# A change to a kernel

A Trainium2 kernel in Tile for eight cores. Each change is traced through the code before it is run; then its result is given, and at the end why.

## The inputs

From the reference program:

~~~python
kernel_name = 'mk_prb_d1_jaxref_r4_e6328b'
~~~

The reference program's inputs, by name, type and shape, before any split over the cores:

~~~text
L0_attn_x: bfloat16 [2, 2048, 256]
L0_attn_W_in: bfloat16 [256, 1024]
L0_attn_conv_w: bfloat16 [4, 1, 512]
L0_attn_conv_b: bfloat16 [512]
L0_attn_W_x: bfloat16 [512, 96]
L0_attn_W_dt: bfloat16 [64, 512]
L0_attn_b_dt: bfloat16 [512]
L0_attn_A_log: bfloat16 [512, 16]
L0_attn_D: bfloat16 [512]
L0_attn_W_out: bfloat16 [512, 256]
L0_ffn_gate_w: bfloat16 [15, 256]
L0_ffn_fc1_w: bfloat16 [15, 512, 256]
L0_ffn_fc1_b: bfloat16 [15, 512]
L0_ffn_geglu_mult: bfloat16 [15, 256]
L0_ffn_fc2_w: bfloat16 [15, 256, 256]
L0_ffn_fc2_b: bfloat16 [15, 256]
L0_ffn_s_fc1_w: bfloat16 [1024, 256]
L0_ffn_s_fc1_b: bfloat16 [1024]
L0_ffn_s_geglu_mult: bfloat16 [512]
L0_ffn_s_fc2_w: bfloat16 [256, 512]
L0_ffn_s_fc2_b: bfloat16 [256]
~~~

## The kernel

This version passes the check below.

~~~python
from contextlib import ExitStack
import numpy as np
import concourse.bass as bass
from concourse import mybir
BF = mybir.dt.bfloat16
F32 = mybir.dt.float32
ACT = mybir.ActivationFunctionType
ALU = mybir.AluOpType
ENG = mybir.EngineType
GROUPS = [list(range(8))]
ALL8 = ("core_a", "core_b", "hbm")
E = 15
NS = 16
def input_shard_spec():
    return {
        "L0_attn_A_log": (("core_b", "hbm"), None),
        "L0_ffn_fc1_w": (None, ("core_b", "hbm"), None),
        "L0_ffn_fc2_w": (None, ("core_b", "hbm"), None),
        "L0_ffn_s_fc1_w": (ALL8, None),
        "L0_ffn_s_fc2_w": (ALL8, None),
    }
def kernel(tc, ins, outs):
    nc = tc.nc
    with ExitStack() as ctx:
        ctx.enter_context(tc.manual_schedule(engines={ENG.PE, ENG.Activation, ENG.DVE, ENG.Pool, ENG.SP}))
        body(tc, nc, ins, outs, ctx)
def body(tc, nc, ins, outs, ctx):
    x = ins["L0_attn_x"]
    out = outs[0]
    const = ctx.enter_context(tc.sbuf_pool(name="const", bufs=1))
    dram = ctx.enter_context(tc.tile_pool(name="dram", bufs=1, space=bass.MemoryType.DRAM))
    accp = ctx.enter_context(tc.psum_pool(name="accp", bufs=1))
    psp = ctx.enter_context(tc.psum_pool(name="psp", bufs=4))
    yps = ctx.enter_context(tc.psum_pool(name="yps", bufs=2))
    ffp = ctx.enter_context(tc.sbuf_pool(name="ffp", bufs=3))
    cbp = ctx.enter_context(tc.sbuf_pool(name="cbp", bufs=4))
    fctx = ExitStack()
    front = fctx.enter_context(tc.sbuf_pool(name="front", bufs=1))
    def ps(shape, dt, name):
        return psp.tile(shape, dt, name=name, tag="ps")
    def ps2(shape, dt, name):
        return yps.tile(shape, dt, name=name, tag="py")
    win = front.tile([128, 2, 512], BF, name="win")
    win2 = const.tile([128, 2, 512], BF, name="win2")
    s1r = front.tile([128, 256], BF, name="s1r")
    s2r = front.tile([32, 512], BF, name="s2r")
    gw = front.tile([15, 256], BF, name="gw")
    wx = front.tile([128, 4, 96], BF, name="wx")
    nc.sync.dma_start(out=s1r[:], in_=ins["L0_ffn_s_fc1_w"][:, :])
    nc.scalar.dma_start(out=gw[:], in_=ins["L0_ffn_gate_w"][:, :])
    ident = const.tile([128, 128], BF, name="ident")
    nc.gpsimd.memset(ident[:], 0.0)
    nc.gpsimd.affine_select(out=ident[:], in_=ident[:], compare_op=ALU.not_equal, fill=1.0,
                            base=0, pattern=[[-1, 128]], channel_multiplier=1)
    v1 = front.tile([56, 128], BF, name="v1")
    nc.gpsimd.dma_start(out=v1[0:16, :], in_=ins["L0_attn_conv_w"].rearrange("k o (m p) -> (k o m) p", p=128))
    nc.gpsimd.dma_start(out=v1[16:20, :], in_=ins["L0_attn_conv_b"].rearrange("(m p) -> m p", p=128))
    pid = nc.partition_id()
    q = pid % 4
    b = pid // 4
    xt = const.tile([128, 4, 256], BF, name="xt")
    xv = x.rearrange("b (c q p) d -> q b c p d", c=4, q=4)
    nc.sync.dma_start(out=xt[:], in_=xv[bass.ds(q, 1), bass.ds(b, 1)].rearrange("q b c p d -> p (q b c) d"))
    xh = front.tile([12, 256], BF, name="xh")
    xrows = x.rearrange("b t d -> (b t) d")
    r0 = b * 2048 + q * 128
    for c in range(4):
        rr = bass.ds((r0 + 4093) % 4096, 3) if c == 0 else bass.ds(r0 + (c * 512 - 3), 3)
        (nc.scalar if c < 2 else nc.gpsimd).dma_start(out=xh[3 * c:3 * c + 3, :], in_=xrows[rr, :])
    tab = np.ones((8, 12, 1), np.float32)
    tab[0, 0:3] = 0.0
    tab[4, 0:3] = 0.0
    masks = nc.inline_tensor(tab, name="halo_masks")
    hm = front.tile([12, 1], F32, name="hm")
    nc.scalar.dma_start(out=hm[:], in_=masks[bass.ds(pid, 1)].rearrange("a p o -> (a p) o"))
    nc.gpsimd.dma_start(out=v1[40:56, :], in_=ins["L0_ffn_geglu_mult"][bass.ds(b * 7, 8)].rearrange("e (m p) -> (e m) p", p=128))
    nc.gpsimd.dma_start(out=v1[20:24, :], in_=ins["L0_attn_b_dt"].rearrange("(m p) -> m p", p=128))
    nc.gpsimd.dma_start(out=v1[24:28, :], in_=ins["L0_attn_D"].rearrange("(m p) -> m p", p=128))
    nc.gpsimd.dma_start(out=v1[28:36, :], in_=ins["L0_ffn_s_fc1_b"].rearrange("(m p) -> m p", p=128))
    nc.gpsimd.dma_start(out=v1[36:40, :], in_=ins["L0_ffn_s_geglu_mult"].rearrange("(m p) -> m p", p=128))
    fc1r = front.tile([128, 8, 256], BF, name="fc1r")
    fc2r = front.tile([128, 4, 256], BF, name="fc2r")
    f1 = ins["L0_ffn_fc1_w"]
    f2 = ins["L0_ffn_fc2_w"]
    def load_half(hf):
        nc.sync.dma_start(out=fc1r[:, 4 * hf:4 * hf + 4, :], in_=f1[bass.ds(b * 7 + 4 * hf, 4)].rearrange("e r d -> r e d"))
        nc.sync.dma_start(out=fc2r[:, 2 * hf:2 * hf + 2, :],
                          in_=f2[bass.ds(b * 7 + 4 * hf, 4)].rearrange("e d f -> (e d) f").rearrange("(i p) f -> p i f", p=128))
    winv = ins["L0_attn_W_in"].rearrange("(k p) n -> p k n", p=128)
    nc.sync.dma_start(out=win[:], in_=winv[:, :, 0:512])
    nc.sync.dma_start(out=s2r[:], in_=ins["L0_ffn_s_fc2_w"][:, :])
    load_half(0)
    nc.sync.dma_start(out=wx[:], in_=ins["L0_attn_W_x"].rearrange("(m p) n -> p m n", p=128))
    wdt = front.tile([64, 512], BF, name="wdt")
    nc.sync.dma_start(out=wdt[:], in_=ins["L0_attn_W_dt"][:, :])
    alog = front.tile([128, NS], BF, name="alog")
    nc.sync.dma_start(out=alog[:], in_=ins["L0_attn_A_log"][:, :])
    v2 = front.tile([60, 128], BF, name="v2")
    nc.sync.dma_start(out=v2[:], in_=ins["L0_ffn_fc1_b"].rearrange("e (m p) -> (e m) p", p=128))
    wout = const.tile([128, 4, 256], BF, name="wout")
    nc.sync.dma_start(out=wout[:], in_=ins["L0_attn_W_out"].rearrange("(m p) n -> p m n", p=128))
    load_half(1)
    nc.sync.dma_start(out=win2[:], in_=winv[:, :, 512:1024])
    b2 = const.tile([16, 256], BF, name="b2")
    nc.sync.dma_start(out=b2[0:15, :], in_=ins["L0_ffn_fc2_b"][:, :])
    nc.sync.dma_start(out=b2[15:16, :], in_=ins["L0_ffn_s_fc2_b"].rearrange("(o n) -> o n", o=1))
    st = front.tile([128, 5, 6], F32, name="st")
    mv = front.tile([128, 5, 2], F32, name="mv")
    rstd = front.tile([128, 4], F32, name="rstd")
    rsth = front.tile([12, 1], F32, name="rsth")
    xn = front.tile([128, 4, 256], BF, name="xn")
    xnh = front.tile([12, 256], BF, name="xnh")
    comb = const.tile([128, 4, 16], BF, name="comb")
    nc.vector.memset(comb[:, :, 15:16], 1.0)
    for c in range(4):
        nc.vector.bn_stats(out=st[:, c, :], in_=xt[:, c, :])
    for c in range(4):
        nc.vector.bn_aggr(out=mv[:, c, :], in_=st[:, c, :])
    nc.vector.tensor_scalar(out=rstd[:], in0=mv[:, 0:4, 1], scalar1=1e-5, scalar2=None, op0=ALU.add)
    nc.scalar.activation(out=rstd[:], in_=rstd[:], func=ACT.Sqrt)
    nc.vector.bn_stats(out=st[0:12, 4, :], in_=xh[:])
    nc.vector.reciprocal(out=rstd[:], in_=rstd[:])
    for c in range(4):
        nc.vector.tensor_scalar(out=xn[:, c, :], in0=xt[:, c, :], scalar1=mv[:, c, 0:1], scalar2=rstd[:, c:c + 1],
                                op0=ALU.subtract, op1=ALU.mult)
        if c == 0:
            nc.vector.bn_aggr(out=mv[0:12, 4, :], in_=st[0:12, 4, :])
        elif c == 1:
            nc.vector.tensor_scalar(out=rsth[:], in0=mv[0:12, 4, 1:2], scalar1=1e-5, scalar2=None, op0=ALU.add)
            nc.scalar.activation(out=rsth[:], in_=rsth[:], func=ACT.Sqrt)
    nc.vector.reciprocal(out=rsth[:], in_=rsth[:])
    nc.vector.tensor_tensor(out=rsth[:], in0=rsth[:], in1=hm[:], op=ALU.mult)
    nc.vector.tensor_scalar(out=xnh[:], in0=xh[:], scalar1=mv[0:12, 4, 0:1], scalar2=rsth[:],
                            op0=ALU.subtract, op1=ALU.mult)
    stage = [const.tile([128, 1152 if i == 0 else 768], BF, name="stage%d" % i) for i in range(4)]
    wag = [const.tile([128, 8, 1152 if i == 0 else 768], BF, name="wag%d" % i) for i in range(4)]
    vt = const.tile([128, 56], F32, name="vt")
    mult = vt[:, 40:56].rearrange("p (e k) -> p k e", k=2)
    pss = ps([128, 384], BF, "pss")
    for k in range(2):
        nc.tensor.transpose(pss[:, k * 128:(k + 1) * 128], s1r[:, k * 128:(k + 1) * 128], ident[:])
    pg = ps2([128, 2, 16], BF, "pg")
    for k in range(2):
        nc.tensor.transpose(pg[:, k, 0:15], gw[:, k * 128:(k + 1) * 128], ident[0:15, 0:15])
    gT = front.tile([128, 2, 15], BF, name="gT")
    nc.scalar.copy(out=gT[:], in_=pg[:, :, 0:15])
    def piece_transposes(i):
        pp = (ps if i == 0 else ps2)([128, 768], BF, "pp")
        for k in range(2):
            for e in range(2):
                o = (k * 2 + e) * 128
                nc.tensor.transpose(pp[:, o:o + 128], fc1r[:, 2 * i + e, k * 128:(k + 1) * 128], ident[:])
        for k in range(2):
            nc.tensor.transpose(pp[:, 512 + k * 128:640 + k * 128], fc2r[:, i, k * 128:(k + 1) * 128], ident[:])
        return pp
    def piece_store(i, pp):
        off = 384 if i == 0 else 0
        if i == 0:
            nc.scalar.copy(out=stage[i][:, off:off + 512], in_=pp[:, 0:512])
        else:
            nc.vector.tensor_copy(out=stage[i][:, off:off + 512], in_=pp[:, 0:512])
        nc.vector.tensor_tensor(out=stage[i][:, off + 512:off + 768].rearrange("p (k e f) -> p k e f", k=2, e=2),
                                in0=pp[:, 512:768].rearrange("p (k e f) -> p k e f", k=2, e=2),
                                in1=mult[:, :, 2 * i:2 * i + 2].unsqueeze(3).to_broadcast([128, 2, 2, 64]), op=ALU.mult)
    xnT = const.tile([128, 2, 4, 131], BF, name="xnT")
    pt = ps([128, 2, 4, 128], BF, "pt")
    for c in range(4):
        for k in range(2):
            nc.tensor.transpose(pt[:, k, c, :], xn[:, c, k * 128:(k + 1) * 128], ident[:])
    ph = ps2([128, 2, 4, 3], BF, "ph")
    for k in range(2):
        nc.tensor.transpose(ph[:, k, :, :].rearrange("p c t -> p (c t)"), xnh[:, k * 128:(k + 1) * 128], ident[0:12, 0:12])
    pv1 = ps2([128, 56], BF, "pv1")
    nc.tensor.transpose(pv1[:], v1[:], ident[0:56, 0:56])
    nc.scalar.copy(out=xnT[:, 1, :, 3:131], in_=pt[:, 1])
    nc.vector.tensor_copy(out=xnT[:, 0, :, 3:131], in_=pt[:, 0])
    nc.vector.tensor_copy(out=xnT[:, :, :, 0:3], in_=ph[:])
    nc.vector.tensor_copy(out=vt[:], in_=pv1[:])
    diag = front.tile([128, 16, 128], BF, name="diag")
    xs = front.tile([128, 4, 4, 131], BF, name="xs")
    u = const.tile([128, 4, 512], BF, name="u")
    sres = const.tile([128, 4, 512], BF, name="sres")
    ex0 = front.tile([128, 1, 2, 4, 2, 128], BF, name="ex0")
    ex1 = const.tile([128, 3, 2, 4, 2, 128], BF, name="ex1")
    for m in range(4):
        for k in range(4):
            i = k * 4 + m
            (nc.vector if m == 0 else nc.gpsimd).tensor_scalar(out=diag[:, i, :], in0=ident[:], scalar1=vt[:, i:i + 1],
                                                              scalar2=None, op0=ALU.mult)
    plg = ps2([128, 4, 16], F32, "plg")
    for m in range(4):
        for hh in range(2):
            pi = ps([128, 2, 131], F32, "pi")
            for k in range(2):
                nc.tensor.matmul(pi[:], win[:, k, m * 128:(m + 1) * 128], xnT[:, k, 2 * hh:2 * hh + 2, :],
                                 start=(k == 0), stop=(k == 1))
            if hh == 0:
                nc.scalar.copy(out=xs[:, m, 0:2, :], in_=pi[:])
            else:
                nc.vector.tensor_copy(out=xs[:, m, 2:4, :], in_=pi[:])
        if m == 0:
            for k in range(4):
                nc.tensor.transpose(pss[:, 256 + k * 32:288 + k * 32], s2r[:, k * 128:(k + 1) * 128], ident[0:32, 0:32])
            nc.scalar.copy(out=stage[0][:, 0:256], in_=pss[:, 0:256])
            nc.vector.tensor_tensor(out=stage[0][:, 256:384].rearrange("p (k f) -> p k f", k=4),
                                    in0=pss[:, 256:384].rearrange("p (k f) -> p k f", k=4),
                                    in1=vt[:, 36:40].unsqueeze(2).to_broadcast([128, 4, 32]), op=ALU.mult)
    pp0 = piece_transposes(0)
    piece_store(0, pp0)
    for c in range(4):
        for k in range(2):
            nc.tensor.matmul(plg[:, c, 0:15], xnT[:, k, c, 3:131], gT[:, k, :], start=(k == 0), stop=(k == 1))
    cc0 = tc.collective(replica_groups=GROUPS, shared_outs=[wag[0][:]], sems=1)
    with cc0 as cc:
        inc = cc.remote_dma_broadcast_einops(wag[0][:], stage[0][:], remote_sem=cc.sems[0], repeat="R p f -> S p R f")
        cc.wait_inc(cc.sems[0], inc, acquire=[wag[0][:]])
    bcd = dram.tile([32, 4, 8, 128], BF, name="bcd")
    cbd = dram.tile([16, 512], BF, name="cbd")
    ogd = dram.tile([8, 128, 3, 256], BF, name="ogd")
    rx1 = dram.tile([128, 3, 8, 2, 128], BF, name="rx1")
    yrd = [dram.tile([128, 8, 128], BF, name="yrd%d" % c) for c in range(3)]
    rx0 = const.tile([128, 8, 2, 128], BF, name="rx0")
    yr3 = const.tile([128, 8, 128], BF, name="yr3")
    og = const.tile([128, 8, 256], BF, name="og")
    cc = ctx.enter_context(tc.collective(
        replica_groups=GROUPS, sems=12,
        shared_outs=[bcd[:], rx0[:], rx1[:], ogd[:], og[:], yr3[:]] + [t[:] for t in wag[1:]] + [t[:] for t in yrd]))
    sem_ids = iter(range(12))
    def send(dst, src, **pattern):
        sem = cc.sems[next(sem_ids)]
        inc = cc.remote_dma_broadcast_einops(dst, src, remote_sem=sem, **pattern)
        cc.wait_inc(sem, inc, acquire=[dst])
    def send_weights(i):
        send(wag[i][:], stage[i][:], repeat="R p f -> S p R f")
    lg = const.tile([128, 4, 15], F32, name="lg")
    t8 = const.tile([128, 4, 8], F32, name="t8")
    nm = const.tile([128, 4], F32, name="nm")
    el = const.tile([128, 4, 15], F32, name="el")
    se = const.tile([128, 4], F32, name="se")
    den = const.tile([128, 4], F32, name="den")
    combf = const.tile([128, 4, 15], F32, name="combf")
    negA = const.tile([128, NS], F32, name="negA")
    px = ps2([96, 512], F32, "px")
    for m in range(4):
        pc = ps([128, 4, 128], F32, "pc")
        for k in range(4):
            nc.tensor.matmul(pc[:], diag[:, k * 4 + m, :], xs[:, m, :, k:k + 128], start=(k == 0), stop=(k == 3))
        nc.scalar.activation(out=u[:, m, :], in_=pc[:].rearrange("p c t -> p (c t)"), func=ACT.Silu, bias=vt[:, 16 + m:17 + m])
        if m >= 2:
            nc.tensor.matmul(px[:], wx[:, m - 2, :], u[:, m - 2, :], start=(m == 2), stop=False)
    for m in range(2, 4):
        nc.tensor.matmul(px[:], wx[:, m, :], u[:, m, :], start=False, stop=(m == 3))
    nc.vector.tensor_copy(out=lg[:], in_=plg[:, :, 0:15])
    for c in range(4):
        nc.vector.max(out=t8[:, c, :], in_=lg[:, c, :])
    nc.vector.tensor_scalar(out=nm[:], in0=t8[:, :, 0], scalar1=-1.0, scalar2=None, op0=ALU.mult)
    xdbl = front.tile([96, 512], BF, name="xdbl")
    nc.vector.tensor_copy(out=xdbl[0:64], in_=px[0:64])
    nc.vector.tensor_copy(out=xdbl[64:96], in_=px[64:96])
    send(bcd[:], xdbl[64:96, :].rearrange("n (c i) -> n c i", c=4), repeat="R n c i -> S n c R i")
    pp1 = piece_transposes(1)
    piece_store(1, pp1)
    pds = []
    for m in range(4):
        pd = ps([128, 512], F32, "pd")
        nc.tensor.matmul(pd[:], wdt[:, m * 128:(m + 1) * 128], xdbl[0:64, :], start=True, stop=True)
        pds.append(pd)
    for lo, hi in ((0, 1), (1, 4)):
        for m in range(4):
            nc.scalar.activation(out=(ex1 if lo else ex0)[:, :, 0, m, 0, :], in_=pds[m][:, lo * 128:hi * 128].rearrange("p (c i) -> p c i", i=128),
                                 func=ACT.Softplus, bias=vt[:, 20 + m:21 + m])
    uv = u[:].rearrange("p m (c i) -> p c m i", c=4)
    def finish_ex(c):
        e = ex0[:, 0] if c == 0 else ex1[:, c - 1]
        nc.vector.tensor_tensor(out=e[:, 0, :, 1, :], in0=e[:, 0, :, 0, :], in1=uv[:, c], op=ALU.mult)
        nc.vector.tensor_copy(out=e[:, 1], in_=e[:, 0])
    finish_ex(0)
    send(rx0[:], ex0[:, 0].rearrange("p b m a i -> p (b m) a i"), rearrange="R p S a i -> S p R a i")
    pp2 = piece_transposes(2)
    piece_store(2, pp2)
    for c in range(1, 4):
        finish_ex(c)
    pp3 = piece_transposes(3)
    piece_store(3, pp3)
    pv2 = ps2([128, 60], BF, "pv2")
    nc.tensor.transpose(pv2[:], v2[:], ident[0:60, 0:60])
    fb = const.tile([128, 60], F32, name="fb")
    nc.vector.tensor_copy(out=fb[:], in_=pv2[:])
    wod = const.tile([128, 4, 256], BF, name="wod")
    for m in range(4):
        nc.gpsimd.tensor_scalar(out=wod[:, m, :], in0=wout[:, m, :], scalar1=vt[:, 24 + m:25 + m], scalar2=None, op0=ALU.mult)
    nc.scalar.activation(out=negA[:], in_=alog[:], func=ACT.Exp)
    nc.vector.tensor_scalar(out=negA[:], in0=negA[:], scalar1=-1.0, scalar2=None, op0=ALU.mult)
    for c in range(4):
        nc.scalar.activation(out=el[:, c, :], in_=lg[:, c, :], func=ACT.Exp, bias=nm[:, c:c + 1], accum_out=se[:, c:c + 1])
    acc = accp.tile([128, 4, 256], F32, name="acc")
    def routing():
        for c in range(4):
            nc.vector.scalar_tensor_tensor(out=combf[:, c, :], in0=lg[:, c, :], scalar=t8[:, c, 2:3], in1=el[:, c, :],
                                           op0=ALU.is_ge, op1=ALU.mult, accum_out=den[:, c:c + 1])
        nc.vector.scalar_tensor_tensor(out=den[:], in0=se[:], scalar=1e-20, in1=den[:], op0=ALU.mult, op1=ALU.add)
        nc.vector.reciprocal(out=den[:], in_=den[:])
        nc.vector.tensor_tensor(out=comb[:, :, 0:15], in0=combf[:], in1=den[:].unsqueeze(2).to_broadcast([128, 4, 15]), op=ALU.mult)
        pcb = ps2([16, 4, 128], BF, "pcb")
        for c in range(4):
            nc.tensor.transpose(pcb[:, c, :], comb[:, c, :], ident[:])
        cbT = const.tile([16, 512], BF, name="cbT")
        nc.vector.tensor_copy(out=cbT[:], in_=pcb[:].rearrange("e c t -> e (c t)"))
        nc.gpsimd.dma_start(out=cbd[:], in_=cbT[:])
        for c in range(4):
            nc.tensor.matmul(acc[:, c, :], cbT[:, c * 128:(c + 1) * 128], b2[:], start=(c % 2 == 0), stop=False, skip_group_check=True)
    def wslot(e):
        hf, i = (0, e) if e < 7 else (1, e - 7)
        return wag[i // 2], (384 if i < 2 else 0), hf, i % 2
    def w1(e, mm, k):
        t, off, hf, i = wslot(e)
        o = off + (k * 2 + i) * 128
        return t[:, hf * 4 + mm, o:o + 128]
    def w2(e, k):
        t, off, hf, i = wslot(e)
        o = off + 512 + (k * 2 + i) * 64
        return t[:, hf * 4:hf * 4 + 4, o:o + 64]
    class Unit:
        def __init__(self, lw1, lw2, bias, e):
            self.lw1, self.lw2, self.bias, self.e = lw1, lw2, bias, e
        def load(self):
            if self.e is not None:
                self.cb = cbp.tile([128, 512], BF, name="cb")
                nc.sync.dma_start(out=self.cb[:], in_=cbd[self.e:self.e + 1, :].to_broadcast([128, 512]))
        def fc1(self):
            self.gl = ffp.tile([128, 2, 512], BF, name="gl", bufs=5)
            self.xh = ffp.tile([128, 2, 512], BF, name="fxh", bufs=3)
            for part, dst, func in ((2, self.gl, ACT.Gelu), (0, self.xh, ACT.Identity)):
                for j in range(2):
                    p = ps([128, 4, 128], F32, "pf")
                    for k in range(2):
                        nc.tensor.matmul(p[:], self.lw1(part + j, k), xnT[:, k, :, 3:131], start=(k == 0), stop=(k == 1))
                    nc.scalar.activation(out=dst[:, j, :], in_=p[:].rearrange("p c t -> p (c t)"), func=func, bias=self.bias(part + j))
        def mul(self):
            nc.vector.tensor_tensor(out=self.gl[:], in0=self.gl[:], in1=self.xh[:], op=ALU.mult)
        def weigh(self):
            if self.e is not None:
                nc.gpsimd.tensor_tensor(out=self.gl[:], in0=self.gl[:], in1=self.cb[:].unsqueeze(1).to_broadcast([128, 2, 512]), op=ALU.mult)
        def fc2(self):
            nr = 8 if self.e is None else 4
            for c in range(4):
                for j in range(2):
                    nc.tensor.matmul(acc[:, c, :].rearrange("p (r d) -> p r d", r=nr), self.gl[:, j, c * 128:(c + 1) * 128],
                                     self.lw2(j), start=False, stop=False, skip_group_check=True)
    units = []
    for s in range(2):
        units.append(Unit(lambda mm, k, s=s: wag[0][:, (mm // 2) * 4 + 2 * s + mm % 2, k * 128:(k + 1) * 128],
                          lambda k, s=s: wag[0][:, :, 256 + (2 * s + k) * 32:256 + (2 * s + k) * 32 + 32],
                          lambda mm, s=s: vt[:, 28 + (mm // 2) * 4 + 2 * s + mm % 2:29 + (mm // 2) * 4 + 2 * s + mm % 2], None))
    for e in (0, 1, 7, 8, 2, 3, 9, 10, 4, 5, 11, 12, 6, 13, 14):
        units.append(Unit(lambda mm, k, e=e: w1(e, mm, k), lambda k, e=e: w2(e, k),
                          lambda mm, e=e: fb[:, e * 4 + mm:e * 4 + mm + 1], e))
    fctx.close()
    bcp = ctx.enter_context(tc.sbuf_pool(name="bcp", bufs=3, reuse_waits="tile"))
    scp = ctx.enter_context(tc.sbuf_pool(name="scp", bufs=4, reuse_waits="tile"))
    dap = ctx.enter_context(tc.sbuf_pool(name="dap", bufs=4, reuse_waits="tile"))
    dlp = ctx.enter_context(tc.sbuf_pool(name="dlp", bufs=2, reuse_waits="tile"))
    hlast = const.tile([128, NS], BF, name="hlast")
    b4 = b * 4
    S = 16
    bcs = {}
    dls = {}
    das = {}
    hs = {}
    pys = {}
    def load_bc(s):
        c, g = s // 4, s % 4
        bb = bcp.tile([128, 4, 512], BF, name="bb")
        cm = bcp.tile([128, 4, 512], BF, name="cm")
        for t, o in ((bb, 0), (cm, 16)):
            nc.sync.dma_start(out=t[:].rearrange("p n (r i) -> p n r i", r=4),
                              in_=bcd[o + 4 * g:o + 4 * g + 4, c, bass.ds(b4, 4), :].unsqueeze(0).to_broadcast([128, 4, 4, 128]))
        bcs[s] = (bb, cm)
    def pick(c):
        dl = dlp.tile([128, 512], BF, name="dl")
        du = dlp.tile([128, 512], BF, name="du")
        for a, t in ((0, dl), (1, du)):
            tv = t[:].rearrange("p (r i) -> p r i", r=4)
            if c == 0:
                nc.vector.tensor_copy(out=tv, in_=rx0[:, bass.ds(b4, 4), a, :])
            else:
                nc.sync.dma_start(out=tv, in_=rx1[:, c - 1, bass.ds(b4, 4), a, :])
        dls[c] = (dl, du)
    def exps(s):
        c, g = s // 4, s % 4
        da = dap.tile([128, 4, 512], F32, name="da")
        for i in range(4):
            n = 4 * g + i
            nc.scalar.activation(out=da[:, i, :], in_=dls[c][0][:], func=ACT.Exp, scale=negA[:, n:n + 1])
        das[s] = da
    def binput(s):
        bb = bcs[s][0]
        nc.vector.tensor_tensor(out=bb[:], in0=bb[:], in1=dls[s // 4][1][:].unsqueeze(1).to_broadcast([128, 4, 512]), op=ALU.mult)
    def scan(s):
        c, g = s // 4, s % 4
        bb = bcs[s][0]
        h = scp.tile([128, 4, 512], BF, name="h")
        hs[s] = h
        for i in range(4):
            n = 4 * g + i
            nc.vector.tensor_tensor_scan(out=h[:, i, :], data0=das[s][:, i, :], data1=bb[:, i, :],
                                         initial=0.0 if c == 0 else hlast[:, n:n + 1], op0=ALU.mult, op1=ALU.add)
            if i == 1 and s + 1 < S:
                binput(s + 1)
            if s == S - 1 and i == 2:
                obs_send()
    def hsave(s):
        c, g = s // 4, s % 4
        if c < 3:
            nc.vector.tensor_copy(out=hlast[:, 4 * g:4 * g + 4], in_=hs[s][:, :, 511])
    def hc(s):
        h, cm = hs[s], bcs[s][1]
        if s < S - 1:
            nc.gpsimd.tensor_tensor(out=h[:], in0=h[:], in1=cm[:], op=ALU.mult)
        else:
            for i in range(3):
                nc.gpsimd.tensor_tensor(out=h[:, i], in0=h[:, i], in1=cm[:, i], op=ALU.mult)
            nc.vector.tensor_tensor(out=h[:, 3], in0=h[:, 3], in1=cm[:, 3], op=ALU.mult)
    def ysum(s):
        c, g = s // 4, s % 4
        if g == 0:
            pys[c] = ps2([128, 512], F32, "py")
        for i in range(4):
            nc.tensor.matmul(pys[c][:], ident[:], hs[s][:, i, :], start=(g == 0 and i == 0), stop=(g == 3 and i == 3))
    def yexchange(c):
        ys = dlp.tile([128, 2, 4, 128], BF, name="ys")
        pv = pys[c][:].rearrange("p (r i) -> p r i", r=4)
        nc.scalar.copy(out=ys[:, 0], in_=pv)
        if c == 3:
            nc.vector.tensor_copy(out=ys[:, 1], in_=pv)
        else:
            nc.scalar.copy(out=ys[:, 1], in_=pv)
        send((yr3 if c == 3 else yrd[c])[:], ys[:].rearrange("p d r i -> p (d r) i"), rearrange="R p S i -> S p R i")
    def ygate(c):
        yg = dlp.tile([128, 4, 128], BF, name="yg", bufs=1)
        if c == 3:
            src = yr3[:, bass.ds(b4, 4), :]
        else:
            nc.sync.dma_start(out=yg[:], in_=yrd[c][:, bass.ds(b4, 4), :])
            src = yg[:]
        nc.vector.tensor_tensor(out=yg[:], in0=src, in1=sres[:, :, c * 128:(c + 1) * 128], op=ALU.mult)
        for m in range(4):
            nc.tensor.matmul(acc[:, c, :], yg[:, m, :], wout[:, m, :], start=False, stop=(m == 3), skip_group_check=True)
    outv = out.rearrange("b (c q p) d -> c p b q d", c=4, q=4)
    def obs_send():
        obs = dlp.tile([128, 3, 256], BF, name="obs", bufs=1)
        nc.vector.tensor_tensor(out=obs[:], in0=acc[:, 0:3, :], in1=xt[:, 0:3, :], op=ALU.add)
        send(ogd[:], obs[:], repeat="R p c f -> S R p c f")
        for c in range(3):
            for bb_ in range(2):
                nc.sync.dma_start(out=outv[c, :, bb_], in_=ogd[4 * bb_:4 * bb_ + 4, :, c, :].rearrange("q p d -> p q d"))
    def residual_gate():
        for m in range(4):
            pr = ps([128, 4, 128], F32, "pr")
            for k in range(2):
                nc.tensor.matmul(pr[:], win2[:, k, m * 128:(m + 1) * 128], xnT[:, k, :, 3:131], start=(k == 0), stop=(k == 1))
            nc.scalar.activation(out=sres[:, m, :], in_=pr[:].rearrange("p c t -> p (c t)"), func=ACT.Silu)
    def skip_path():
        nc.vector.tensor_tensor(out=u[:], in0=u[:], in1=sres[:], op=ALU.mult)
        for c in range(4):
            for m in range(4):
                nc.tensor.matmul(acc[:, c, :], u[:, m, c * 128:(c + 1) * 128], wod[:, m, :], start=False, stop=False, skip_group_check=True)
    fc1_at = {0: [0, 1], 2: [2, 3], 4: [4, 5], 5: [6, 7], 7: [8, 9], 8: [10, 11], 10: [12, 13], 11: [14, 15, 16]}
    exp_at = {1: [2, 3, 4], 3: [5, 6, 7], 6: [8, 9, 10], 9: [11, 12, 13], 12: [14, 15]}
    mul_at = {1: [0, 1], 4: [2, 3], 6: [4, 5], 7: [6, 7], 9: [8, 9], 10: [10, 11], 12: [12, 13], 13: [14, 15], 14: [16]}
    load_bc(0)
    load_bc(1)
    load_bc(2)
    pick(0)
    binput(0)
    exps(0)
    exps(1)
    for s in range(S):
        for i in mul_at.get(s - 1, ()):
            units[i].fc2()
        scan(s)
        hsave(s)
        hc(s)
        if s == 0:
            routing()
        for i in fc1_at.get(s, ()):
            units[i].load()
            units[i].fc1()
        if s >= 1:
            ysum(s - 1)
        if s == 0:
            send(rx1[:], ex1[:].rearrange("p c b m a i -> p c (b m) a i"), rearrange="R p c S a i -> S p c R a i")
        if s == 1:
            pick(1)
        for t in exp_at.get(s, ()):
            exps(t)
        if s == 1:
            residual_gate()
        for i in mul_at.get(s, ()):
            units[i].mul()
            units[i].weigh()
        if s == 5:
            skip_path()
        if s % 4 == 0 and s:
            yexchange(s // 4 - 1)
        if s % 4 == 2 and s > 4:
            ygate(s // 4 - 1)
        if s in (3, 7):
            pick((s + 1) // 4 + 1)
        if s in (2, 4, 6):
            send_weights(s // 2)
        if s + 3 < S:
            load_bc(s + 3)
    ysum(S - 1)
    yexchange(3)
    ygate(3)
    ob = dlp.tile([128, 256], BF, name="ob", bufs=1)
    nc.vector.tensor_tensor(out=ob[:], in0=acc[:, 3, :], in1=xt[:, 3, :], op=ALU.add)
    send(og[:], ob[:], repeat="R p f -> S p R f")
    for bb_ in range(2):
        nc.scalar.dma_start(out=outv[3, :, bb_], in_=og[:, 4 * bb_:4 * bb_ + 4, :])
~~~

## The check

Each version is built for the chip and then run in the instruction-level simulator with its race detector on. The run must end, and the outputs must be finite and agree with the reference within bounds. A version can fail by a data race, a semaphore race, a deadlock, NaN or inf, wrong values, a read of memory that it has not written, or a refusal by the build. The simulator fills memory that was never written with NaN and refuses most reads of bytes that still belong to an earlier tile. Tile gives a tile its slot at its first write; tiles of one tag take their slots in the order in which the code first writes them, while other ready work may be reordered; a deadlock over slots is found when the kernel is built.

## Change 1, to the kernel above

~~~diff
--- before.py
+++ after.py
@@ -407,7 +407,7 @@
                                          initial=0.0 if c == 0 else hlast[:, n:n + 1], op0=ALU.mult, op1=ALU.add)
             if i == 1 and s + 1 < S:
                 binput(s + 1)
-            if s == S - 1 and i == 2:
+            if s == S - 1 and i == 0:
                 obs_send()
     def hsave(s):
         c, g = s // 4, s % 4
@@ -465,9 +465,8 @@
         for c in range(4):
             for m in range(4):
                 nc.tensor.matmul(acc[:, c, :], u[:, m, c * 128:(c + 1) * 128], wod[:, m, :], start=False, stop=False, skip_group_check=True)
-    fc1_at = {0: [0, 1], 2: [2, 3], 4: [4, 5], 5: [6, 7], 7: [8, 9], 8: [10, 11], 10: [12, 13], 11: [14, 15, 16]}
+    fc1_at = {0: [0, 1], 2: [2, 3], 4: [4, 5], 5: [6, 7], 7: [8, 9], 8: [10, 11], 10: [12, 13], 11: [14], 12: [15, 16]}
     exp_at = {1: [2, 3, 4], 3: [5, 6, 7], 6: [8, 9, 10], 9: [11, 12, 13], 12: [14, 15]}
-    mul_at = {1: [0, 1], 4: [2, 3], 6: [4, 5], 7: [6, 7], 9: [8, 9], 10: [10, 11], 12: [12, 13], 13: [14, 15], 14: [16]}
     load_bc(0)
     load_bc(1)
     load_bc(2)
@@ -475,18 +474,28 @@
     binput(0)
     exps(0)
     exps(1)
+    def merge(i):
+        units[i].mul()
+        units[i].weigh()
+    early = {13: [14, 15]}
+    late = {1: [0, 1], 4: [2, 3], 6: [4, 5], 7: [6, 7], 9: [8, 9], 10: [10, 11], 11: [12, 13], 13: [16]}
     for s in range(S):
-        for i in mul_at.get(s - 1, ()):
+        for i in early.get(s - 1, []) + late.get(s - 1, []):
             units[i].fc2()
+        for i in early.get(s, ()):
+            merge(i)
         scan(s)
         hsave(s)
         hc(s)
         if s == 0:
             routing()
+        if s % 4 == 0 and s:
+            ysum(s - 1)
+            yexchange(s // 4 - 1)
         for i in fc1_at.get(s, ()):
             units[i].load()
             units[i].fc1()
-        if s >= 1:
+        if s % 4:
             ysum(s - 1)
         if s == 0:
             send(rx1[:], ex1[:].rearrange("p c b m a i -> p c (b m) a i"), rearrange="R p c S a i -> S p c R a i")
@@ -496,15 +505,12 @@
             exps(t)
         if s == 1:
             residual_gate()
-        for i in mul_at.get(s, ()):
-            units[i].mul()
-            units[i].weigh()
+        for i in late.get(s, ()):
+            merge(i)
         if s == 5:
             skip_path()
-        if s % 4 == 0 and s:
-            yexchange(s // 4 - 1)
-        if s % 4 == 2 and s > 4:
-            ygate(s // 4 - 1)
+        if s in (7, 11, 14):
+            ygate({7: 0, 11: 1, 14: 2}[s])
         if s in (3, 7):
             pick((s + 1) // 4 + 1)
         if s in (2, 4, 6):
~~~

### Trace

1. Hunks in order.
 - `scan`: `obs_send()` moves from row `i == 2` to `i == 0` of s=15. It touches `acc` (PSUM), tag `obs`, `ogd` and one of the 12 semaphores.
 - `fc1_at`: units 15 and 16 move from s=11 to s=12. This touches tags `cb` (4 slots), `gl` (5), `fxh` (3) and `ps` (4).
 - `mul_at` becomes `early` {13: 14,15} and `late`, with a helper `merge`. Units 12,13 move from s=12 to s=11, and 16 from s=14 to s=13.
 - Loop head: fc2 follows both tables, and the early merge sits before `scan(13)`.
 - At s=4, 8, 12, `ysum(s-1)` and `yexchange` move ahead of fc1. They touch tag `py` (2), tag `ys` (2) and `yrd`.
 - `ygate` 0 and 1 move from s=6, 10 to s=7, 11; `ygate(2)` stays at s=14. Tag `yg` has 1 slot.

2. Is each unit merged and accumulated exactly once, in that order? `late` holds 0–13 and 16, and `early` holds 14,15, which makes 17 units. fc2 uses key s-1: 0,1 at s=2; 2,3 at 5; 4,5 at 7; 6,7 at 8; 8,9 at 10; 10,11 at 11; 12,13 at 12; and 14,15,16 at 14. Every fc1 comes before its merge: 12,13 have fc1 at 10 and merge at 11; 14 has fc1 at 11 and 15,16 at 12, with merges at 13. Each `.get` default on the fc2 line is `[]`, so list addition is legal. No unit is lost.

3. `gl`, five slots. Unit i reuses unit i-5's slot after that unit's fc2. First trips: unit 5 (s=4) needs fc2(0), at s=2. Middle: unit 9 (s=7) needs fc2(4), at the head of 7; unit 13 (s=10) needs fc2(8), at the head of 10. Last: units 15,16 (s=12) need fc2(10,11), at s=11. Every release is earlier in code than the reuse.

4. `fxh`, three slots. Unit i reuses unit i-3's slot after that mul.
 - s=4: `fc1(5)` needs mul(2), which is later in the code of the same trip. Could this close a cycle? ACT stalls on its fxh write, but DVE reaches mul(2) after `scan(4)`. That scan needs `exps(4)` (ACT, s=1), the `h` slot of scan 0 (ysum(0), PE, s=1) and bb(4). `binput(5)` inside it needs bb(5), loaded at s=2. None lies behind the stalled ACT or PE work.
 - s=5: unit 7 needs mul(4) at s=6. `scan(6)` needs exps(6) from s=3, ysum(2) from s=3, bb(6) and bb(7) from s=3 and 4. `hsave(5)` and `skip_path` precede it, using `sres` from s=1. Unit 6 needs mul(3) at 4. No cycle.
 - Unit 9 (s=7) needs mul(6), later at 7. `scan(7)` uses exps(7) from s=3 and ysum(3), now at the start of s=4's PE work.
 - Unit 11 (s=8) needs mul(8) at s=9: `scan(9)` needs exps(9) from s=6, ysum(5) from s=6, and binput(10) needs bb(10) loaded at s=7. That load shares SP with the s=8 cb loads but comes before them. `yexchange(1)` now precedes the stalled fc1. No cycle.
 - Unit 13 (s=10) needs mul(10), later at 10; scan(10) uses exps(10) from s=6. Units 14,15,16 need mul(11,12,13), at 10, 11, 11. These close.

5. The SP path in the s=8 case deserves its own check: mul(8) precedes weigh(8), and `load(11)` needs weigh(7), done at s=7. For `cb` in general unit i reuses i-4: load 6,7 (s=5) after weigh 2,3 (s=4); load 8,9 (7) after 4,5 (6); 10,11 (8) after 6,7 (7); 12,13 (10) after 8,9 (9); 14 (11) after 10 (10); 15,16 (12) after 11,12 (10, 11). All are earlier in code.

6. Does the early merge before `scan(13)` hang DVE? mul(14,15) waits for ACT's fc1(15), issued at s=12. ACT before it has the `yexchange(2)` copies, which wait for ysum(11) on PE, which waits for `hc(11)` on Pool. PE also has fc2(12,13), waiting for weigh(12,13), at s=11 on Pool. None depends on scan(13). ACT's own earlier `exps(13)` needs the `da` slot of scan(9). On Pool, weigh(14,15) now precedes `hc(13)` and needs cb(15), whose load on SP follows `load_bc(14)`, which needs hc(11). That is already earlier on Pool. No cycle.

7. `merge` multiplies on DVE and then on Pool, all in SBUF bf16 tiles of the same shapes as before, so no operand becomes illegal. The Trainium skill's warning that program order does not make same-engine reads safe is covered by tracked tile dependencies: fc1 writes `gl` and `xh`, mul reads both, weigh reads `gl`, fc2 reads `gl`.

8. `ysum`/`yexchange` early. At s=4, ysum(3) finishes group 0 with g=3 and `stop` on row 3; the two ACT copies read the finished `pys[0]`; `send` follows. `if s % 4` then covers the other trips, so ysum(0..14) each run once, in order, and `ysum(15)` stays at the end. The next `pys` starts at s=5 with the other `py` slot. ysum reads `hs[s-1]` after `hc(s-1)`, and the `h` slot is released no later than before. For all cores, the sends depend only on earlier trips, so an earlier wait for arrivals cannot wait on something placed after itself.

9. `ygate`: c=0 at s=7 reads `yrd[0]`, sent at s=4 and acquired by `cc.wait_inc(sem, inc, acquire=[dst])`; c=1 at 11 reads the send of 8; c=2 at 14 the send of 12. `sres` is written at s=1. The single `yg` slot passes from matmuls at 7 to the load at 11, then 14, then after the loop. At s=7 the yg load sits before `pick(3)` on SP; pick(3) feeds exps(12) at s=9, and yg waits only for the s=4 exchange. It closes.

10. `obs_send` at row 0: are `acc[:, 0:3]` final? The last writes in code are fc2(14,15,16) at the head of s=14 and `ygate(2)` at s=14. At s=15, `early.get(14, [])` and `late.get(14, [])` are empty. So no contribution is left out. DVE waits for ygate(2) matmuls; PE reaches them after ysum(13), needing hc(13), issued before on Pool. If Pool carries the send, it precedes hc(15), which needs only scan(15).

11. PSUM bank collision around `obs`? `acc` is 4 KiB per partition, so chunks 2 and 3 share a bank. The only later PE write there is `ygate(3)`, after the read in code and on the same tile, hence ordered. PE's ysum(14) writes a `py` bank. The Trainium skill's PSUM page says matmuls complete in program order, so ygate(2) completing covers the earlier chunk-3 fc2 writes.

12. Semaphores: bcd, rx0, rx1, three weights, three yrd, ogd, yr3 and og make 12 of `sems=12`. At s=4 `yexchange(0)` still precedes `send_weights(2)`. Each send has its own semaphore. Weight use stays late enough: unit 14 (e=6, wag[3]) runs at s=11 after the send at s=6.

13. No fault was found. The riskiest new access is row 0's read of `acc`, closed by the fc2 of units 14–16 at the head of s=14 and `ygate(2)` in that trip; next is the early merge ahead of `scan(13)`, closed by step 6. The forecast is a pass.

Verdict before the run: it passes the check (chance of passing: 88 in 100).

### Result

The version passed the check.

## Why change 1 passed

A near version deadlocked:

~~~text
concourse.bass_interp.DeadlockException: Deadlock detected!
Tile cb_1262 (needed by I-1263, InstDMACopy from kernel.py::329) is waiting for a slot of tag 'cb' (without tag= or offset=, a tile's tag is its name) of pool 'cbp' (bufs=4); all of that tag's slots are held by cb_1146, cb_1166, cb_1222, cb_1242.
Tile fxh_1245 (needed by I-1257, InstActivation from kernel.py::338) is waiting for a slot of tag 'fxh' (without tag= or offset=, a tile's tag is its name) of pool 'ffp' (bufs=3); all of that tag's slots are held by fxh_1149, fxh_1169, fxh_1225.
[cut]
~~~

From that version to this one:

~~~diff
--- before.py
+++ after.py
@@ -466,5 +466,5 @@
             for m in range(4):
                 nc.tensor.matmul(acc[:, c, :], u[:, m, c * 128:(c + 1) * 128], wod[:, m, :], start=False, stop=False, skip_group_check=True)
-    fc1_at = {0: [0, 1], 2: [2, 3], 4: [4, 5], 5: [6, 7], 7: [8, 9], 8: [10, 11], 10: [12, 13], 11: [14, 15, 16]}
+    fc1_at = {0: [0, 1], 2: [2, 3], 4: [4, 5], 5: [6, 7], 7: [8, 9], 8: [10, 11], 10: [12, 13], 11: [14], 12: [15, 16]}
     exp_at = {1: [2, 3, 4], 3: [5, 6, 7], 6: [8, 9, 10], 9: [11, 12, 13], 12: [14, 15]}
     load_bc(0)
@@ -479,5 +479,5 @@
         units[i].weigh()
     early = {13: [14, 15]}
-    late = {1: [0, 1], 4: [2, 3], 6: [4, 5], 7: [6, 7], 9: [8, 9], 10: [10, 11], 12: [12, 13], 13: [16]}
+    late = {1: [0, 1], 4: [2, 3], 6: [4, 5], 7: [6, 7], 9: [8, 9], 10: [10, 11], 11: [12, 13], 13: [16]}
     for s in range(S):
         for i in early.get(s - 1, []) + late.get(s - 1, []):
@@ -511,5 +511,5 @@
             skip_path()
         if s in (7, 11, 14):
-            ygate((s + 1) // 4 - 1 if s != 14 else 2)
+            ygate({7: 0, 11: 1, 14: 2}[s])
         if s in (3, 7):
             pick((s + 1) // 4 + 1)
~~~

The riskiest place is trip s=11, where `ygate` now runs. Its `yg` load is on SP behind that trip's cb loads, and its DVE multiply stands ahead of `scan(12)`.

In the near version, s=11 held units 14, 15, 16 and `late` merged 12, 13 at s=12. The message shows the last cb waiting on four holders, which are units 12 to 15, and fxh for unit 15 waiting on 12 to 14. Both waits end only with merge(12): weigh frees cb and mul frees fxh.

Merge(12) stands on DVE behind the s=11 `ygate` multiply, which waits for the `yg` load, queued on SP behind the blocked cb load of unit 16. That closes the cycle. The links beyond the two slot waits are read from the code; the message is cut.

The passing kernel also had 14, 15, 16 at s=11 and 12, 13 merged at s=12, but its `ygate` ran at s=6, 10 and 14, so nothing on DVE ahead of merge(12) waited behind that load.

Here `11: [12, 13]` merges before `ygate`, and `11: [14], 12: [15, 16]` leaves no cb load ahead of the `yg` load that waits for a later merge (unit 14's waits for weigh(10), at s=10). The near index also made c=1 at s=7 and c=2 at s=11, each before its yrd is sent (s=8 and s=12), and left c=0 out; the part of the message shown reports nothing of this.

On a chip. No chip run of this version is shown, and a pass in the simulator leaves that open.

The trace in hindsight. The forecast was right. Steps 4 and 5 decide it: unit 15 needs mul(12) and unit 16 needs weigh(12), both now at s=11, ahead of the s=12 allocations. Step 9 covered the `yg` load against `pick(3)` but never joined it with the cb loads before it on SP, so the cycle was closed in effect, not named; step 13 ranked the row 0 read of `acc` riskiest. Step 10 says hc(15) "needs only scan(15)": it also reads `cm` of s=15, loaded at s=12. Step 10's "If Pool carries the send" rests on an unprinted choice. The pass settles, for the check, the early merge and the earlier `obs_send`.

To carry over. When a step that loads on a queue and then computes is moved into a trip, check which slot-waiting loads stand before it on that queue and whether the release of those slots stands behind its compute on the other engine.
